# Projection item order (V transpose moved ahead of the first Q head) and the matching issue order on the scalar, vector, tensor and sync queues

A Trainium2 kernel in raw Bass, reviewed for correctness before it was run.

## The reference

~~~python
import numpy as np
import jax
import jax.numpy as jnp
def _softmax(x, axis=-1):
    return jax.nn.softmax(x, axis=axis)
def _gelu(x):
    return jax.nn.gelu(x, approximate=True)
def _silu(x):
    return jax.nn.silu(x)
def _sigmoid(x):
    return jax.nn.sigmoid(x)
def _layernorm(x, axis=-1, eps=1e-05):
    m = jnp.mean(x, axis=axis, keepdims=True)
    v = jnp.var(x, axis=axis, keepdims=True)
    return (x - m) / jnp.sqrt(v + eps)
def _scatter_add(tgt, idx, src, axis=0):
    return tgt.at[idx].add(src)
def _segment_sum(src, seg, n):
    return jax.ops.segment_sum(src, seg, n)
kernel_name = 'mk_prb_d1_jaxref_r8_002e7b'
def setup_inputs(seed: int=0):
    np.random.seed(seed)
    _w = jnp.asarray
    def _L0_attn_setup():
        import jax, jax.numpy as jnp
        import numpy as np
        D_MODEL = 512
        N_Q = 32
        N_KV = 8
        HD = 128
        SLIDE = 64
        def _gqa_swa_attention(q, k, v, slide):
            B, Hq, N, D = q.shape
            Hkv = k.shape[1]
            G = Hq // Hkv
            qg = q.reshape(B, Hkv, G, N, D)
            scale = 1.0 / jnp.sqrt(jnp.asarray(D, q.dtype))
            s = jnp.einsum('bhgnd,bhmd->bhgnm', qg, k) * scale
            i = jnp.arange(N)[:, None]
            j = jnp.arange(N)[None, :]
            mask = j <= i
            if slide > 0:
                mask = mask & (i - j < slide)
            s = jnp.where(mask[None, None, None], s, jnp.asarray(-jnp.inf, s.dtype))
            p = jax.nn.softmax(s, axis=-1)
            o = jnp.einsum('bhgnm,bhmd->bhgnd', p, v)
            return o.reshape(B, Hq, N, D)
        key = jax.random.key(seed)
        ks = jax.random.split(key, 5)
        std = 0.01
        x = jax.random.normal(ks[0], (2, 256, D_MODEL), dtype=jnp.float32)
        wq = jax.random.normal(ks[1], (N_Q * HD, D_MODEL), dtype=jnp.float32) * std
        wk = jax.random.normal(ks[2], (N_KV * HD, D_MODEL), dtype=jnp.float32) * std
        wv = jax.random.normal(ks[3], (N_KV * HD, D_MODEL), dtype=jnp.float32) * std
        wo = jax.random.normal(ks[4], (D_MODEL, N_Q * HD), dtype=jnp.float32) * std
        return {'x': x, 'wq': wq, 'wk': wk, 'wv': wv, 'wo': wo}
    _L0_attn_in = _L0_attn_setup()
    def _L0_ffn_setup():
        import jax, jax.numpy as jnp
        import numpy as np
        TOP_K = 2
        key = jax.random.key(seed)
        k0, k1, k2 = jax.random.split(key, 3)
        B, S, D, H, E = (4, 256, 512, 512, 8)
        sc = 1.0 / np.sqrt(D).astype(np.float32)
        x = jax.random.normal(k0, (B, S, D), dtype=jnp.float32)
        W_gate = jax.random.normal(k1, (D, E), dtype=jnp.float32) * sc
        b_gate = jnp.zeros((E,), dtype=jnp.float32)
        W_e = jax.random.normal(k2, (E, D, H), dtype=jnp.float32) * sc
        b_e = jnp.zeros((E, H), dtype=jnp.float32)
        return {'x': x, 'W_gate': W_gate, 'b_gate': b_gate, 'W_e': W_e, 'b_e': b_e}
    _L0_ffn_in = _L0_ffn_setup()
    _d = {'L0_attn_x': _L0_attn_in['x'], 'L0_attn_wq': _L0_attn_in['wq'], 'L0_attn_wk': _L0_attn_in['wk'], 'L0_attn_wv': _L0_attn_in['wv'], 'L0_attn_wo': _L0_attn_in['wo'], 'L0_ffn_W_gate': _L0_ffn_in['W_gate'], 'L0_ffn_b_gate': _L0_ffn_in['b_gate'], 'L0_ffn_W_e': _L0_ffn_in['W_e'], 'L0_ffn_b_e': _L0_ffn_in['b_e']}
    _x0 = _d['L0_attn_x']
    _d['L0_attn_x'] = jax.random.normal(jax.random.fold_in(jax.random.key(seed), 1), (2, 512, 512), dtype=_x0.dtype)
    del _x0
    return _d
def reference(L0_attn_x, L0_attn_wq, L0_attn_wk, L0_attn_wv, L0_attn_wo, L0_ffn_W_gate, L0_ffn_b_gate, L0_ffn_W_e, L0_ffn_b_e):
    def _L0_attn_ref(x, wq, wk, wv, wo):
        import jax, jax.numpy as jnp
        import numpy as np
        D_MODEL = 512
        N_Q = 32
        N_KV = 8
        HD = 128
        SLIDE = 64
        def _gqa_swa_attention(q, k, v, slide):
            B, Hq, N, D = q.shape
            Hkv = k.shape[1]
            G = Hq // Hkv
            qg = q.reshape(B, Hkv, G, N, D)
            scale = 1.0 / jnp.sqrt(jnp.asarray(D, q.dtype))
            s = jnp.einsum('bhgnd,bhmd->bhgnm', qg, k) * scale
            i = jnp.arange(N)[:, None]
            j = jnp.arange(N)[None, :]
            mask = j <= i
            if slide > 0:
                mask = mask & (i - j < slide)
            s = jnp.where(mask[None, None, None], s, jnp.asarray(-jnp.inf, s.dtype))
            p = jax.nn.softmax(s, axis=-1)
            o = jnp.einsum('bhgnm,bhmd->bhgnd', p, v)
            return o.reshape(B, Hq, N, D)
        B, N, _ = x.shape
        q = (x @ wq.T).reshape(B, N, N_Q, HD).transpose(0, 2, 1, 3)
        k = (x @ wk.T).reshape(B, N, N_KV, HD).transpose(0, 2, 1, 3)
        v = (x @ wv.T).reshape(B, N, N_KV, HD).transpose(0, 2, 1, 3)
        o = _gqa_swa_attention(q, k, v, SLIDE)
        o = o.transpose(0, 2, 1, 3).reshape(B, N, N_Q * HD)
        return o @ wo.T
    def _L0_ffn_ref(x, W_gate, b_gate, W_e, b_e):
        import jax, jax.numpy as jnp
        import numpy as np
        TOP_K = 2
        logits = x @ W_gate + b_gate
        _, top_idx = jax.lax.top_k(logits, TOP_K)
        y_all = jax.nn.relu(jnp.einsum('bsd,edh->bseh', x, W_e) + b_e)
        y = jnp.take_along_axis(y_all, top_idx[..., None], axis=2)
        return y.mean(axis=2)
    x = L0_attn_x
    xn = _layernorm(x, axis=-1)
    x = x + _L0_attn_ref(xn, L0_attn_wq, L0_attn_wk, L0_attn_wv, L0_attn_wo) + _L0_ffn_ref(xn, L0_ffn_W_gate, L0_ffn_b_gate, L0_ffn_W_e, L0_ffn_b_e)
    return x
_drawn_inputs = setup_inputs
def setup_inputs(seed=0):
    import zlib
    import numpy as np
    out = dict(_drawn_inputs(seed))
    spreads = {'L0_ffn_b_gate': (0.0, 0.1), 'L0_ffn_b_e': (0.0, 0.1)}
    factors = {'L0_attn_wq': 8.0, 'L0_attn_wk': 8.0, 'L0_attn_wv': 3.003, 'L0_attn_wo': 2.969}
    for name, (base, spread) in spreads.items():
        noise = np.random.default_rng([zlib.crc32(name.encode()), seed]).standard_normal(out[name].shape)
        drawn = base * np.exp(spread * noise) if base else spread * noise
        out[name] = jnp.asarray(drawn.astype(out[name].dtype))
    for name, factor in factors.items():
        out[name] = (out[name] * factor).astype(out[name].dtype)
    return out
~~~

## The kernel before

This version passed the check below.

Parts that the change does not touch are left out, as marked.

~~~python
import concourse.bass as bass
from concourse import mybir
from contextlib import ExitStack
P = 128
NB, NTOK, DM = 2, 512, 512
ROWS = NB * NTOK
T = ROWS // P
TB = NTOK // P
KC = DM // P
HD = 128
HG = 4
G = 8
E = 8
W = 64
NJ = NTOK // W
KCOLS = W + NTOK
MT = 2 * ROWS // P + E - 1
MP = -(-MT // G)
ML = MT - (G - 1) * MP
NEG = -3.0e38
EPS = 1e-5
ITEM = [("k", 0), ("v", 0), ("q", 0), ("t", 0), ("q", 1), ("q", 2), ("q", 3)]
NI = len(ITEM)
HI_COUNT = [sum(k != "v" for k, _ in ITEM[:i + 1]) for i in range(NI)]
NH = HI_COUNT[-1]
STEPS = T + 2
ITEMS = {0: [(1, 2), (1, 3)], 1: [(1, 4), (1, 5)], 3: [(1, 6)],
         5: [(2, 0), (2, 1)], 6: [(2, 2), (2, 3)], 7: [(2, 4)], 8: [(2, 5), (2, 6)], 9: [(3, 0), (3, 1)]}
ITEM_AHEAD = (1,)
Y_AHEAD = (2,)
X_STEP = {1: 0, 3: 1, 5: 2}
Y_STEP = {2: 0, 4: 1, 7: 2}
XG_BUF = [0, 1, 0]
CHUNKS = ["e0a", "e0b", "o0", "o1", "e1a", "e1b", "kv", "q0", "q1", "e2a", "e2b"]
SLOT = {"e0a": 0, "e0b": 1, "o0": 2, "o1": 3, "e1a": 0, "e1b": 1, "kv": 2, "q0": 3, "q1": 0, "e2a": 1, "e2b": 2}
FIRST = ["kv", "q0", "q1"]
NC, NF = len(CHUNKS), len(FIRST)
SUM_FIRST = [6, 7]
WARM = 40
FREE = 1
def chunks_of(last):
    return [c for c in CHUNKS if not (last and (c in FIRST or c in ("e2a", "e2b")))]
def tile_at(steps, step, last):
    c = steps.get(step)
    return None if c is None or (last and c >= ML) else c
def split_count(g, name, last=False):
    return NF + g * NC + chunks_of(last).index(name) + 1
def arrived(g, name, last=False):
    slot = SLOT[name]
    ahead = sum(SLOT[c] == slot for c in FIRST)
    a_pass = sum(SLOT[c] == slot for c in CHUNKS)
    order = chunks_of(last)
    return 16 * ahead + g * (16 * a_pass) + 16 * sum(SLOT[c] == slot for c in order[:order.index(name) + 1])
def build(nc, x, wq, wkv, wo, wg, bg, we, be, out):
    fp32, f32r, bf16 = mybir.dt.float32, mybir.dt.float32r, mybir.dt.bfloat16
    u32, i32 = mybir.dt.uint32, mybir.dt.int32
    ALU = mybir.AluOpType
    ACT = mybir.ActivationFunctionType
    AX = mybir.AxisListType
    SCALE = float(HD) ** -0.5
    xn_rows = nc.dram_tensor("xn_rows", (ROWS + P, DM), fp32, kind="Internal").ap()
    y_rows = nc.dram_tensor("y_rows", (ROWS + P, DM), fp32, kind="Internal").ap()
    NZ = 3
    ctx = ExitStack()
    with ctx:
        def sb(name, shape, dt=fp32):
            return ctx.enter_context(nc.sbuf_tensor(name, shape, dt))
        def pair(name, shape):
            return sb(name + "_hi", shape, f32r), sb(name + "_lo", shape, f32r)
        def sem(name):
            return ctx.enter_context(nc.semaphore(name))
        xT = pair("xT", [P, KC, ROWS])
        w_kv = pair("w_kv", [P, 2, KC, P])
        w_q = pair("w_q", [P, HG, KC, P])
        w_o = pair("w_o", [P, HG, DM])
        w_e = pair("w_e", [P, KC, DM])
        stage = sb("stage", [P, 4, 1024])
# ... lines 78 to 139 left out
        def bank(name):
            return ctx.enter_context(nc.psum_tensor(name, [P, 512], fp32))
        p_item = [bank("p_item0"), bank("p_item1")]
        p_scores = ctx.enter_context(nc.psum_tensor("p_scores", [P, 4, 2, P], fp32))
# ... lines 144 to 158 left out
        pad_kept = sem("pad_kept")
        lgT_mm, lgT_out, lg_mm, lg_read = sem("lgT_mm"), sem("lgT_out"), sem("lg_mm"), sem("lg_read")
        member_done, rank_mm, routed = sem("member_done"), sem("rank_mm"), sem("routed")
        tiles_done, lanes_done, table_mm, table_done = sem("tiles_done"), sem("lanes_done"), sem("table_mm"), sem("table_done")
        v_shifted = sem("v_shifted")
        item_mm, item_hi, item_out = sem("item_mm"), sem("item_hi"), sem("item_out")
        s_mm, s_masked, s_read, s_max = sem("s_mm"), sem("s_masked"), sem("s_read"), sem("s_max")
        p_exp, p_inv, p_norm = sem("p_exp"), sem("p_inv"), sem("p_norm")
        pt_mm, pt_hi, pt_lo = sem("pt_mm"), sem("pt_hi"), sem("pt_lo")
        o_mm, o_hi, o_lo = sem("o_mm"), sem("o_hi"), sem("o_lo")
        out_mm, out_acc = sem("out_mm"), sem("out_acc")
        idx_done = sem("idx_done")
        xg_in = [sem("xg_in0"), sem("xg_in1")]
        x_mm, x_hi, x_lo = sem("x_mm"), sem("x_hi"), sem("x_lo")
        y_mm, y_bias, y_relu = sem("y_mm"), sem("y_bias"), sem("y_relu")
        y_added = sem("y_added")
        summed, stored = sem("summed"), sem("stored")
        def F(a):
            return a.bitcast(fp32)
        def nth(g, half, i):
            return g * (2 * NI) + half * NI + i
        def items_in(step, last):
            return [(half, i) for half, i in ITEMS.get(step, []) if half == 1 or not last]
        def unit(g, u):
            return FREE + g * T + u
        def tile(g, c):
            return FREE + g * MP + c
        block = ctx.enter_context(nc.Block())
        @block.sync
        def _(sp):
            att = {"kv": lambda g: wkv[g, :, :], "q0": lambda g: wq[g, :, 0:1024], "q1": lambda g: wq[g, :, 1024:2048],
                   "o0": lambda g: wo[g, :, 0:1024], "o1": lambda g: wo[g, :, 1024:2048]}
            for t in range(T):
                sp.dma_start(acc[:, t, :], x[t * P:(t + 1) * P, :]).then_inc(x_in[t], 16)
                if t == TB - 1:
                    sp.dma_start(stage[:, SLOT["kv"], :], att["kv"](0)).then_inc(w_in[SLOT["kv"]], 16)
            sp.dma_start(wg_f[:, :, :], wg.rearrange("(k p) e -> p k e", p=P)).then_inc(small_in, 16)
            sp.dma_start(bg_b[:, :], bg.partition_broadcast(P)).then_inc(small_in, 16)
            for c in FIRST[1:]:
                sp.dma_start(stage[:, SLOT[c], :], att[c](0)).then_inc(w_in[SLOT[c]], 16)
            sp.wait_ge(cleared, 1)
            sp.dma_start(xn_rows[ROWS:ROWS + P, :], y[:, :]).then_inc(pad_kept, 16)
            for t in range(T):
                sp.wait_ge(ln_xn, t + 1)
                sp.dma_start(xn_rows[t * P:(t + 1) * P, :], ring[:, t % 4, :]).then_inc(xn_kept[t % 4], 16)
            def shift_v(g, half):
                b = half % 2
                sp.wait_ge(item_out, nth(g, half, 3) + 1)
                blocks = F(v_both)[:, b, :, :, :, :].rearrange("p h c o d -> p (h c) o d")
                sp.dma_start(blocks[W:P, :, 0, :], blocks[0:W, :, 1, :]).then_inc(v_shifted, 16)
                for h in range(2):
                    c = h * TB
                    sp.dma_start(blocks[0:W, c + 1:c + TB, 0, :], blocks[W:P, c:c + TB - 1, 1, :]).then_inc(v_shifted, 16)
            sp.wait_ge(consts, 1)
            shift_v(0, 0)
            sp.wait_ge(routed, 1)
            sp.wait_ge(table_mm, 1)
            def a_pass(g, last):
                order = chunks_of(last)
                for n, name in enumerate(order):
                    s = SLOT[name]
                    prev = [c for c in order[:n] if SLOT[c] == s]
                    sp.wait_ge(w_split, split_count(g, prev[-1], last) if prev else NF + g * NC)
                    if name[0] == "e":
                        c, half = int(name[1]), "ab".index(name[2])
                        if half == 0:
                            e = sp.value_load(expert[0:1, bass.ds(g * MP + c, 1)], min_val=0, max_val=E - 1)
                        src = we[bass.ds(e, 1), :, half * 1024:(half + 1) * 1024].rearrange("o p n -> (o p) n")
                        sp.dma_start(stage[:, s, :], src).then_inc(w_in[s], 16)
                        if half == 1:
                            sp.wait_ge(y_bias, tile(g, c))
                            sp.dma_start(be_b[:, :], be[bass.ds(e, 1), :].rearrange("o n -> (o n)").partition_broadcast(P)
                                         ).then_inc(be_in, 16)
                    else:
                        sp.dma_start(stage[:, s, :], att[name](g + 1 if name in FIRST else g)).then_inc(w_in[s], 16)
                    if name == "e1a":
                        shift_v(g, 1)
                if not last:
                    shift_v(g, 2)
            with sp.Fori(0, G - 1) as g:
                a_pass(g, False)
            a_pass(G - 1, True)
            sp.wait_ge(y_added, 16 * (NZ + MT))
            sp.wait_ge(w_split, split_count(G - 1, "e1b", True))
            for t in range(T):
                sp.dma_start(y_in[:, t, :], y_rows[t * P:(t + 1) * P, :]).then_inc(x_in[t], 16)
            for t in range(T):
                sp.wait_ge(summed, T if t in SUM_FIRST else len(SUM_FIRST) + t + 1)
                sp.wait_ge(out_acc, unit(G - 1, t + 1))
                sp.dma_start(out[t * P:(t + 1) * P, :], acc[:, t, :]).then_inc(stored, 16)
            sp.wait_ge(stored, 16 * T)
        @block.gpsimd
        def _(pool):
            pool.sem_inc(idx_done, FREE)
            chain = [0]
# ... lines 254 to 371 left out
        @block.scalar
        def _(act):
            for signal in (p_exp, pt_hi, o_hi, x_hi, y_relu):
                act.sem_inc(signal, FREE)
            hi_of = {"kv": w_kv[0][:, :, :, :].rearrange("p a k m -> p (a k m)")}
            for n in range(2):
                hi_of[f"q{n}"] = w_q[0][:, 2 * n:2 * n + 2, :, :].rearrange("p a k m -> p (a k m)")
                hi_of[f"o{n}"] = w_o[0][:, 2 * n:2 * n + 2, :].rearrange("p k m -> p (k m)")
                for c in range(MP):
                    hi_of[f"e{c}{'ab'[n]}"] = w_e[0][:, 2 * n:2 * n + 2, :].rearrange("p k m -> p (k m)")
            def hi(name, count):
                act.wait_ge(w_in[SLOT[name]], count)
                nc.scalar.copy(hi_of[name], stage[:, SLOT[name], :]).then_inc(w_hi, 1)
            def item(g, half, i):
                kind, n = ITEM[i]
                if kind == "v":
                    return
                b = half % 2
                act.wait_ge(item_mm, nth(g, half, i) + 1)
                src = p_item[(half * NI + i) % 2]
                if kind == "k":
                    nc.scalar.copy(kT[0][:, b, W:KCOLS], src[:, :]).then_inc(item_hi, 1)
                elif kind == "q":
                    nc.scalar.copy(qT[0][:, b, :, n, :],
                                   src[:, :].rearrange("p (j q) -> p j q", j=NJ)).then_inc(item_hi, 1)
                else:
                    nc.scalar.copy(v[0][:, b, :, 1, :],
                                   src[:, :].rearrange("p (j d) -> p j d", j=4)).then_inc(item_hi, 1)
            def root(half):
                act.wait_ge(ln_var, half + 1)
                at = slice(half * TB, (half + 1) * TB)
                nc.scalar.activation(sd[:, at], ve[:, at], ACT.Sqrt).then_inc(ln_sd, 1)
            def x_hi_half(t):
                act.wait_ge(ln_t, t + 1)
                nc.scalar.copy(xT[0][:, :, t * P:(t + 1) * P],
                               p_ln[t % 4][:, :].rearrange("p (k c) -> p k c", k=KC)).then_inc(ln_hi, 1)
            root(0)
            hi("kv", 16)
            for t in range(TB):
                x_hi_half(t)
            hi("q0", 16)
            hi("q1", 16)
            root(1)
            item(0, 0, 0)
            x_hi_half(4)
            x_hi_half(5)
            item(0, 0, 2)
            x_hi_half(6)
            x_hi_half(7)
            def logits_out(h):
                act.wait_ge(lgT_mm, h + 1)
                nc.scalar.copy(lgT[:, h * 512:(h + 1) * 512], p_logit[h]).then_inc(lgT_out, 1)
            logits_out(0)
            item(0, 0, 3)
            logits_out(1)
            for i in range(4, NI):
                item(0, 0, i)
            item(0, 1, 0)
            item(0, 1, 1)
            def a_pass(g, last):
                for s in range(STEPS):
                    mine = items_in(s, last)
                    ahead = int(s in ITEM_AHEAD)
                    for half, i in mine[:ahead]:
                        item(g, half, i)
                    if 1 <= s <= T:
                        act.wait_ge(pt_mm, unit(g, s))
                        nc.scalar.copy(pT[0][:, :, :, :].rearrange("p j h q -> p (j h q)"),
                                       p_pt[:, :]).then_inc(pt_hi, 1)
                    if s < T:
                        act.wait_ge(s_max, unit(g, s + 1))
                        for c in range(4):
                            e = nc.scalar.activation(pr[:, s % 2, c, :], pr[:, s % 2, c, :], ACT.Exp,
                                                     bias=nmax[:, s % 2, c:c + 1], scale=1.0,
                                                     accum_out=rsum[:, s % 2, c:c + 1])
                        e.then_inc(p_exp, 1)
                    for half, i in mine[ahead:]:
                        item(g, half, i)
                    if s == 0:
                        act.wait_ge(y_mm, tile(g, 0))
                        for name in ("e0a", "e0b"):
                            hi(name, arrived(g, name, last))
                        act.wait_ge(out_mm, unit(g, 0))
                        for name in ("o0", "o1"):
                            hi(name, arrived(g, name, last))
                    if s == 4 and not last:
                        for name in FIRST[1:]:
                            hi(name, arrived(g, name))
                    if tile_at(X_STEP, s, last) is not None:
                        act.wait_ge(x_mm, tile(g, X_STEP[s]) + 1)
                        nc.scalar.copy(xgT[0][:, :, :].rearrange("p k c -> p (k c)"), p_y[:, :]).then_inc(x_hi, 1)
                    if tile_at(Y_STEP, s, last) is not None:
                        c = Y_STEP[s]
                        act.wait_ge(y_bias, tile(g, c) + 1)
                        act.wait_ge(y_added, 16 * NZ + g * (16 * MP) + 16 * c)
                        nc.scalar.activation(y[:, :], p_y[:, :], ACT.Relu, scale=0.5).then_inc(y_relu, 1)
                    if 1 <= s <= T:
                        act.wait_ge(o_mm, unit(g, s))
                        nc.scalar.copy(oT[0][:, :, :].rearrange("p h (j q) -> p j h q", j=2),
                                       p_o[:, :].rearrange("p (j h q) -> p j h q", j=2, h=HG)).then_inc(o_hi, 1)
                    if s in (2, 4) and tile_at(Y_STEP, {2: 4, 4: 7}[s], last) is not None:
                        act.wait_ge(y_mm, tile(g, s // 2))
                        for name in (f"e{s // 2}a", f"e{s // 2}b"):
                            hi(name, arrived(g, name, last))
                    if s == 3 and not last:
                        act.wait_ge(item_mm, nth(g, 2, 0))
                        hi("kv", arrived(g, "kv"))
            with act.Fori(0, G - 1) as g:
                a_pass(g, False)
            a_pass(G - 1, True)
        @block.vector
        def _(dve):
# ... lines 484 to 490 left out
            def item(g, half, i):
                kind, n = ITEM[i]
                b = half % 2
                src = p_item[(half * NI + i) % 2]
                if kind == "v":
                    dve.wait_ge(item_mm, nth(g, half, i) + 1)
                    nc.vector.tensor_copy(vT[:, :], src[:, :]).then_inc(item_out, 1)
                    return
                dve.wait_ge(item_hi, g * (2 * NH) + half * NH + HI_COUNT[i])
                if kind == "k":
                    nc.vector.tensor_tensor(kT[1][:, b, W:KCOLS], src[:, :], F(kT[0])[:, b, W:KCOLS],
                                            ALU.subtract).then_inc(item_out, 1)
                elif kind == "q":
                    nc.vector.tensor_tensor(qT[1][:, b, :, n, :], src[:, :].rearrange("p (j q) -> p j q", j=NJ),
                                            F(qT[0])[:, b, :, n, :], ALU.subtract).then_inc(item_out, 1)
                else:
                    nc.vector.tensor_tensor(v[1][:, b, :, 1, :], src[:, :].rearrange("p (j d) -> p j d", j=4),
                                            F(v[0])[:, b, :, 1, :], ALU.subtract).then_inc(item_out, 1)
            def statistics(half):
                at = slice(half * TB, (half + 1) * TB)
                for t in range(half * TB, (half + 1) * TB):
                    dve.wait_ge(x_in[t], 16)
                    nc.vector.bn_stats(stats[:, t, :], acc[:, t, :]).then_inc(dve_chain, 1)
                    chain[0] += 1
                dve.wait_ge(dve_chain, chain[0])
                for t in range(half * TB, (half + 1) * TB):
                    ins = nc.vector.bn_aggr(mv[:, t, :], stats[:, t, :])
                link(ins)
                nc.vector.tensor_scalar(ve[:, at], mv[:, at, 1], EPS, None, ALU.add).then_inc(ln_var, 1)
                dve.wait_ge(ln_var, half + 1)
                dve.wait_ge(ln_sd, half + 1)
                link(nc.vector.reciprocal(rs[:, at], sd[:, at]))
                link(nc.vector.tensor_tensor(tmp[:, at], rs[:, at], rs[:, at], ALU.mult))
                link(nc.vector.tensor_tensor(tmp[:, at], tmp[:, at], ve[:, at], ALU.mult))
                link(nc.vector.tensor_scalar(tmp[:, at], tmp[:, at], -0.5, 1.5, ALU.mult, ALU.add))
                link(nc.vector.tensor_tensor(rs[:, at], rs[:, at], tmp[:, at], ALU.mult))
            def xn(t):
                if t >= 4:
                    dve.wait_ge(ln_t, t - 3)
                    dve.wait_ge(xn_kept[t % 4], 16)
                nc.vector.tensor_scalar(ring[:, t % 4, :], acc[:, t, :], mv[:, t, 0:1], rs[:, t:t + 1],
                                        ALU.subtract, ALU.mult).then_inc(ln_xn, 1)
            def xlo(t):
                dve.wait_ge(ln_hi, t + 1)
                at = slice(t * P, (t + 1) * P)
                nc.vector.tensor_tensor(xT[1][:, :, at], p_ln[t % 4][:, :].rearrange("p (k c) -> p k c", k=KC),
                                        F(xT[0])[:, :, at], ALU.subtract).then_inc(ln_lo, 1)
            statistics(0)
            for t in range(TB):
                xn(t)
            for t in range(TB):
                xlo(t)
            statistics(1)
            xn(4)
            item(0, 0, 0)
            xn(5)
            item(0, 0, 1)
            xlo(4)
            xn(6)
            xlo(5)
            xn(7)
            item(0, 0, 2)
            xlo(6)
            xlo(7)
            item(0, 0, 3)
            dve.wait_ge(lg_mm, 1)
            dve.wait_ge(small_in, 32)
            nc.vector.tensor_tensor(lg[:, :, :], p_y[:, 0:T * E].rearrange("p (t e) -> p t e", t=T),
                                    bg_b[:, :].unsqueeze(1).to_broadcast([P, T, E]), ALU.add).then_inc(lg_read, 1)
            dve.wait_ge(lg_read, 1)
            for t in range(T):
                ins = nc.vector.max(top[:, t, :], lg[:, t, :])
            link(ins)
            for t in range(T):
                ins = nc.vector.max_index(topi[:, t, :], top[:, t, :], lg[:, t, :])
            link(ins)
            link(nc.vector.tensor_copy(topf[:, :, :], topi[:, :, 0:2]))
            dve.wait_ge(consts, 1)
            for s in range(4):
                dve.wait_ge(xn_kept[s], 16 * (T // 4))
            dve.wait_ge(ln_t, T)
            n_tk = 2 * T
            def over(a, n, m):
                return a.unsqueeze(2).to_broadcast([P, n, m])
            def row(a, n, m):
                return a.unsqueeze(1).to_broadcast([P, n, m])
            link(nc.vector.tensor_tensor(is_top, row(iota_e[:, :], n_tk, E),
                                         over(topf[:, :, :].rearrange("p t k -> p (t k)"), n_tk, E), ALU.is_equal))
            by_k = is_top.rearrange("p (t k) e -> p t k e", k=2)
            nc.vector.tensor_tensor(member[:, :, :], by_k[:, :, 0, :], by_k[:, :, 1, :],
                                    ALU.add).then_inc(member_done, 1)
            item(0, 0, 4)
            dve.wait_ge(rank_mm, 1)
            ahead = p_out[:, 0:T * E].rearrange("p (t o e) -> p t o e", t=T, o=1).to_broadcast([P, T, 2, E])
            link(nc.vector.tensor_tensor(prod.rearrange("p (t k) e -> p t k e", k=2), by_k, ahead, ALU.mult))
            nc.vector.tensor_tensor(cmp_n, over(p_out[:, T * E:T * E + E], E, 8), row(steps[:, :], E, 8), ALU.is_gt)
            link(nc.vector.tensor_reduce(rank[:, :], prod, AX.X, ALU.add))
            nc.vector.tensor_reduce(tiles_e[:, :], cmp_n, AX.X, ALU.add)
            link(nc.vector.tensor_tensor(cmp_q, over(rank[:, :], n_tk, 7), row(steps[:, 1:8], n_tk, 7), ALU.is_ge))
            nc.vector.tensor_tensor(prod_e, before[:, :, :], row(tiles_e[:, :], E, E), ALU.mult)
            link(nc.vector.tensor_reduce(rfull[:, :], cmp_q, AX.X, ALU.add))
            nc.vector.scalar_tensor_tensor(pos[:, :], rfull[:, :], float(-P), rank[:, :], ALU.mult, ALU.add)
            link(nc.vector.tensor_reduce(tile0[:, :], prod_e, AX.X, ALU.add))
            item(0, 0, 5)
            nc.vector.tensor_tensor(prod2, is_top, row(tile0[:, :], n_tk, E), ALU.mult)
            link(nc.vector.tensor_tensor(tile1[:, :], tile0[:, :], tiles_e[:, :], ALU.add))
            nc.vector.tensor_tensor(cmp_t, over(iota_t[:, :], MT, E), row(tile1[:, :], MT, E), ALU.is_ge)
            link(nc.vector.tensor_reduce(rtile[:, :], prod2, AX.X, ALU.add))
            link(nc.vector.tensor_reduce(expert_f[:, :], cmp_t, AX.X, ALU.add))
            nc.vector.tensor_scalar(expert[:, :], expert_f[:, :], float(E - 1), None, ALU.min).then_inc(routed, 1)
            link(nc.vector.tensor_tensor(in_tile[:, :], rtile[:, :], rfull[:, :], ALU.add))
            nc.vector.tensor_tensor(is_tile, row(iota_t[:, :], n_tk, MT), over(in_tile[:, :], n_tk, MT), ALU.is_equal)
# ... lines 603 to 611 left out
            def add_out(g, u, last):
                dve.wait_ge(out_mm, unit(g, u + 1))
                if last and u in SUM_FIRST:
                    dve.wait_ge(summed, SUM_FIRST.index(u) + 1)
                nc.vector.tensor_tensor(acc[:, u, :], p_out[:, :], acc[:, u, :], ALU.add).then_inc(out_acc, 1)
            def a_pass(g, last):
                for s in range(STEPS):
                    mine = items_in(s, last)
                    ahead = int(s in ITEM_AHEAD)
                    for half, i in mine[:ahead]:
                        item(g, half, i)
                    if s < T:
# ... lines 624 to 641 left out
                    if 1 <= s <= T:
                        dve.wait_ge(pt_hi, unit(g, s))
                        nc.vector.tensor_tensor(pT[1][:, :, :, :].rearrange("p j h q -> p (j h q)"), p_pt[:, :],
                                                F(pT[0])[:, :, :, :].rearrange("p j h q -> p (j h q)"),
                                                ALU.subtract).then_inc(pt_lo, 1)
                    for half, i in mine[ahead:1]:
                        item(g, half, i)
                    sum_first = s > TB and not mine
                    if sum_first:
                        add_out(g, s - 2, last)
                    if s < T:
                        dve.wait_ge(p_exp, unit(g, s + 1))
                        nc.vector.reciprocal(rinv[:, :], rsum[:, s % 2, :]).then_inc(p_inv, 1)
                        dve.wait_ge(p_inv, unit(g, s + 1))
                        nc.vector.tensor_tensor(pr[:, s % 2, :, :], pr[:, s % 2, :, :], over(rinv[:, :], 4, P),
                                                ALU.mult).then_inc(p_norm, 1)
                    for half, i in mine[1:]:
                        item(g, half, i)
                    if tile_at(X_STEP, s, last) is not None:
                        dve.wait_ge(x_hi, tile(g, X_STEP[s]) + 1)
                        nc.vector.tensor_tensor(xgT[1][:, :, :].rearrange("p k c -> p (k c)"), p_y[:, :],
                                                F(xgT[0])[:, :, :].rearrange("p k c -> p (k c)"),
                                                ALU.subtract).then_inc(x_lo, 1)
                    if tile_at(Y_STEP, s, last) is not None:
                        c = Y_STEP[s]
                        dve.wait_ge(y_mm, tile(g, c) + 1)
                        dve.wait_ge(be_in, g * (16 * MP) + 16 * (c + 1))
                        nc.vector.tensor_tensor(p_y[:, :], p_y[:, :], be_b[:, :], ALU.add).then_inc(y_bias, 1)
                    if s >= 2 and not sum_first:
                        add_out(g, s - 2, last)
                    if 1 <= s <= T:
                        dve.wait_ge(o_hi, unit(g, s))
                        nc.vector.tensor_tensor(oT[1][:, :, :].rearrange("p h (j q) -> p j h q", j=2),
                                                p_o[:, :].rearrange("p (j h q) -> p j h q", j=2, h=HG),
                                                F(oT[0])[:, :, :].rearrange("p h (j q) -> p j h q", j=2),
                                                ALU.subtract).then_inc(o_lo, 1)
            with dve.Fori(0, G - 1) as g:
                a_pass(g, False)
            a_pass(G - 1, True)
        @block.tensor
        def _(pe):
            for signal in (s_mm, pt_mm, o_mm, out_mm, x_mm, y_mm):
                pe.sem_inc(signal, FREE)
            def product(out_ap, terms):
                n = 0
                for (ah, al), (bh, bl) in terms:
                    for a, b in ((ah, bh), (ah, bl), (al, bh)):
                        n += 1
                        ins = nc.tensor.matmul(out_ap, a, b, start=(n == 1), stop=(n == 3 * len(terms)))
                return ins
            def cut(halves, *index):
                return halves[0][index], halves[1][index]
            A = slice(None)
            def item(g, half, i, last=False):
                kind, n = ITEM[i]
                b = half % 2
                dst = p_item[(half * NI + i) % 2]
                if i == 0 and half in (0, 2):
                    pe.wait_ge(w_split, 1 if half == 0 else split_count(g, "kv"))
                if i == 2 and half in (0, 2):
                    pe.wait_ge(w_split, 2 if half == 0 else split_count(g, "q0"))
                if i == 5 and half in (0, 2):
                    pe.wait_ge(w_split, NF if half == 0 else split_count(g, "q1"))
                if half != 0 or i >= 2:
                    pe.wait_ge(item_out, nth(g, half, i - 1))
                if kind == "t":
                    for c in range(TB):
                        ins = nc.tensor.transpose(dst[:, c * P:(c + 1) * P], vT[:, c * P:(c + 1) * P], ident[:, :])
                else:
                    w, m = {"k": (w_kv, 0), "v": (w_kv, 1), "q": (w_q, n)}[kind]
                    ins = product(dst[:, :], [(cut(w, A, m, k, A), cut(xT, A, k, slice(b * NTOK, (b + 1) * NTOK)))
                                              for k in range(KC)])
                ins.then_inc(item_mm, 1)
            def x_transposed(t):
                pe.wait_ge(ln_xn, t + 1)
                if t >= 4:
                    pe.wait_ge(ln_lo, t - 3)
                for k in range(KC):
                    ins = nc.tensor.transpose(p_ln[t % 4][:, k * P:(k + 1) * P], ring[:, t % 4, k * P:(k + 1) * P],
                                              ident[:, :])
                ins.then_inc(ln_t, 1)
            pe.wait_ge(ident_made, 1)
            for _ in range(WARM):
                nc.tensor.transpose(p_item[1][:, 0:P], ident[:, :], ident[:, :])
            for t in range(TB):
                x_transposed(t)
            for _ in range(WARM // 4):
                nc.tensor.transpose(p_item[1][:, 0:P], ident[:, :], ident[:, :])
            pe.wait_ge(ln_lo, TB)
            item(0, 0, 0)
            item(0, 0, 1)
            x_transposed(4)
            x_transposed(5)
            item(0, 0, 2)
            x_transposed(6)
            x_transposed(7)
            def logits(h):
                pe.wait_ge(ln_lo, (h + 1) * TB)
                for k in range(KC):
                    for n, a in enumerate(xT):
                        ins = nc.tensor.matmul(p_logit[h], xgT[0][:, k, :], a[:, k, h * 512:(h + 1) * 512],
                                               start=(k + n == 0), stop=(k + n == KC))
                ins.then_inc(lgT_mm, 1)
            pe.wait_ge(wg_done, 1)
            logits(0)
            item(0, 0, 3)
            logits(1)
            for t in range(T):
                pe.wait_ge(lgT_out, t // TB + 1)
                ins = nc.tensor.matmul(p_y[:, t * E:(t + 1) * E], lgT[:, t * P:(t + 1) * P], fold[:, :],
                                       start=True, stop=True)
            ins.then_inc(lg_mm, 1)
            item(0, 0, 4)
            pe.wait_ge(member_done, 1)
            for t in range(T - 1):
                n = T - 1 - t
                nc.tensor.matmul(p_out[:, (t + 1) * E:T * E], ones[:, :],
                                 member[:, t:t + 1, :].to_broadcast([P, n, E]), start=(t == 0), stop=False,
                                 skip_group_check=True)
            nc.tensor.matmul(p_out[:, 0:T * E], below[:, :], member[:, :, :].rearrange("p t e -> p (t e)"),
                             start=False, stop=True, skip_group_check=True)
            for t in range(T):
                ins = nc.tensor.matmul(p_out[:, T * E:T * E + E], ones[:, :], member[:, t, :],
                                       start=(t == 0), stop=(t == T - 1), skip_group_check=True)
            ins.then_inc(rank_mm, 1)
            for i in range(5, NI):
                item(0, 0, i)
            item(0, 1, 0)
            item(0, 1, 1)
            pe.wait_ge(lanes_done, 3)
            for a in range(2 * T):
                ins = nc.tensor.matmul(p_out[:, P:P + 2 * MT], is_lane[:, a, :],
                                       row_parts[:, a, :, :].rearrange("p h i -> p (h i)"),
                                       start=(a == 0), stop=(a == 2 * T - 1), skip_group_check=True)
            ins.then_inc(table_mm, 1)
            def expert(g, s, last):
                if tile_at(Y_STEP, s, last) is not None:
                    c = Y_STEP[s]
                    pe.wait_ge(w_split, split_count(g, f"e{c}b", last))
                    pe.wait_ge(x_lo, tile(g, c) + 1)
                    product(p_y[:, :], [(cut(xgT, A, k, A), cut(w_e, A, k, A)) for k in range(KC)]).then_inc(y_mm, 1)
            def a_pass(g, last):
                for s in range(STEPS):
                    mine = items_in(s, last)
                    ahead = int(s in ITEM_AHEAD)
                    for half, i in mine[:ahead]:
                        item(g, half, i)
                    if s < T:
                        b, t = divmod(s, TB)
                        pe.wait_ge(item_out, nth(g, 1 + b, 0))
                        pe.wait_ge(s_read, unit(g, s))
                        if s == 0:
                            pe.wait_ge(consts, 1)
# ... lines 795 to 805 left out
                    if 1 <= s <= T:
# ... lines 807 to 811 left out
                        ins.then_inc(pt_mm, 1)
                    late = len(mine) - int(s in ITEM_AHEAD)
                    for half, i in mine[ahead:late]:
                        item(g, half, i)
                    if tile_at(X_STEP, s, last) is not None:
# ... lines 817 to 858 left out
def kernel(**inputs):
# ... lines 860 to 879 left out
    args = [nc.dram_tensor(f"in_{n}", v.shape, mybir.dt.from_np(v.dtype), kind="ExternalInput").ap()
            for n, v in a.items()]
    args.append(nc.dram_tensor("out_0", (ROWS, DM), mybir.dt.float32, kind="ExternalOutput").ap())
# ... lines 883 to 886 left out
~~~

## The change

The change moves the V transpose item `("t", 0)` directly behind the V projection, so the transposed V is ready earlier and its shifting DMAs can start sooner. Item indices in `shift_v` and in the `w_split` wait for `q0` follow the new order. The preamble issues items 2 and 3 together ahead of the last two x transposes. ScalarE also evacuates the first item of step 0 before that step's exponentials, through the new `OUT_AHEAD`.

~~~diff
--- before.py
+++ after.py
@@ -18,16 +18,17 @@
 MP = -(-MT // G)
 ML = MT - (G - 1) * MP
 NEG = -3.0e38
 EPS = 1e-5
-ITEM = [("k", 0), ("v", 0), ("q", 0), ("t", 0), ("q", 1), ("q", 2), ("q", 3)]
+ITEM = [("k", 0), ("v", 0), ("t", 0), ("q", 0), ("q", 1), ("q", 2), ("q", 3)]
 NI = len(ITEM)
 HI_COUNT = [sum(k != "v" for k, _ in ITEM[:i + 1]) for i in range(NI)]
 NH = HI_COUNT[-1]
 STEPS = T + 2
 ITEMS = {0: [(1, 2), (1, 3)], 1: [(1, 4), (1, 5)], 3: [(1, 6)],
          5: [(2, 0), (2, 1)], 6: [(2, 2), (2, 3)], 7: [(2, 4)], 8: [(2, 5), (2, 6)], 9: [(3, 0), (3, 1)]}
 ITEM_AHEAD = (1,)
+OUT_AHEAD = (0, 1)
 Y_AHEAD = (2,)
 X_STEP = {1: 0, 3: 1, 5: 2}
 Y_STEP = {2: 0, 4: 1, 7: 2}
 XG_BUF = [0, 1, 0]
@@ -202,9 +203,9 @@
                 sp.wait_ge(ln_xn, t + 1)
                 sp.dma_start(xn_rows[t * P:(t + 1) * P, :], ring[:, t % 4, :]).then_inc(xn_kept[t % 4], 16)
             def shift_v(g, half):
                 b = half % 2
-                sp.wait_ge(item_out, nth(g, half, 3) + 1)
+                sp.wait_ge(item_out, nth(g, half, 2) + 1)
                 blocks = F(v_both)[:, b, :, :, :, :].rearrange("p h c o d -> p (h c) o d")
                 sp.dma_start(blocks[W:P, :, 0, :], blocks[0:W, :, 1, :]).then_inc(v_shifted, 16)
                 for h in range(2):
                     c = h * TB
@@ -415,24 +416,24 @@
             item(0, 0, 0)
             x_hi_half(4)
             x_hi_half(5)
             item(0, 0, 2)
+            item(0, 0, 3)
             x_hi_half(6)
             x_hi_half(7)
             def logits_out(h):
                 act.wait_ge(lgT_mm, h + 1)
                 nc.scalar.copy(lgT[:, h * 512:(h + 1) * 512], p_logit[h]).then_inc(lgT_out, 1)
             logits_out(0)
-            item(0, 0, 3)
             logits_out(1)
             for i in range(4, NI):
                 item(0, 0, i)
             item(0, 1, 0)
             item(0, 1, 1)
             def a_pass(g, last):
                 for s in range(STEPS):
                     mine = items_in(s, last)
-                    ahead = int(s in ITEM_AHEAD)
+                    ahead = int(s in OUT_AHEAD)
                     for half, i in mine[:ahead]:
                         item(g, half, i)
                     if 1 <= s <= T:
                         act.wait_ge(pt_mm, unit(g, s))
@@ -547,13 +548,13 @@
             item(0, 0, 1)
             xlo(4)
             xn(6)
             xlo(5)
+            item(0, 0, 2)
             xn(7)
-            item(0, 0, 2)
+            item(0, 0, 3)
             xlo(6)
             xlo(7)
-            item(0, 0, 3)
             dve.wait_ge(lg_mm, 1)
             dve.wait_ge(small_in, 32)
             nc.vector.tensor_tensor(lg[:, :, :], p_y[:, 0:T * E].rearrange("p (t e) -> p t e", t=T),
                                     bg_b[:, :].unsqueeze(1).to_broadcast([P, T, E]), ALU.add).then_inc(lg_read, 1)
@@ -697,9 +698,9 @@
                 b = half % 2
                 dst = p_item[(half * NI + i) % 2]
                 if i == 0 and half in (0, 2):
                     pe.wait_ge(w_split, 1 if half == 0 else split_count(g, "kv"))
-                if i == 2 and half in (0, 2):
+                if i == 3 and half in (0, 2):
                     pe.wait_ge(w_split, 2 if half == 0 else split_count(g, "q0"))
                 if i == 5 and half in (0, 2):
                     pe.wait_ge(w_split, NF if half == 0 else split_count(g, "q1"))
                 if half != 0 or i >= 2:
@@ -732,8 +733,9 @@
             item(0, 0, 1)
             x_transposed(4)
             x_transposed(5)
             item(0, 0, 2)
+            item(0, 0, 3)
             x_transposed(6)
             x_transposed(7)
             def logits(h):
                 pe.wait_ge(ln_lo, (h + 1) * TB)
@@ -743,9 +745,8 @@
                                                start=(k + n == 0), stop=(k + n == KC))
                 ins.then_inc(lgT_mm, 1)
             pe.wait_ge(wg_done, 1)
             logits(0)
-            item(0, 0, 3)
             logits(1)
             for t in range(T):
                 pe.wait_ge(lgT_out, t // TB + 1)
                 ins = nc.tensor.matmul(p_y[:, t * E:(t + 1) * E], lgT[:, t * P:(t + 1) * P], fold[:, :],
~~~

## The check

The check is the build for the chip, then a run in the instruction-level simulator with its race detector on. The run must end, and the outputs must be finite and agree with the reference within bounds. The ways it can end:

A. it passes
B. a data race: two accesses to the same memory (SBUF, PSUM or DRAM) that nothing orders, a PSUM bank conflict among them
C. a semaphore race: a wait that different increments can meet, or an increment or clear that is not ordered with a wait and can change what the wait sees
D. deadlock or hang: instructions wait on each other for ever, whether the build finds the cycle, the simulator stops, or the run times out
E. NaN or inf turns up in an output or on the way
F. wrong values: finite, but they differ from the reference by more than the check allows
G. a read of memory that was never written or still holds another tile's data, or an access out of bounds
H. the build refuses the kernel: no space, an operand or instruction that the hardware rules do not allow, or a check of the builder such as low-precision accumulation
I. the chip stops the program with an error

## The review, before the run

**vT, written by VectorE and read by TensorE (least trusted).** The "v" item ends in `nc.vector.tensor_copy(vT[:, :], src[:, :]).then_inc(item_out, 1)`. The "t" item then reads it with `nc.tensor.transpose(dst[:, c * P:(c + 1) * P], vT[:, c * P:(c + 1) * P], ident[:, :])`. The only wait on `item_out` in TensorE's `item` is `pe.wait_ge(item_out, nth(g, half, i - 1))`. For item n that requires n-1 completions, so items 0 to n-2 are out. This is the two-bank reuse rule for `p_item`, and it does not state that the preceding item is out.

- Before: t had index 3 and waited for 2. That covers k and v, so vT was ordered by the same wait.
- After: t has index 2 and waits for `nth(0, 0, 1)` = 1. That covers k only. The vT copy raises the count to 2, so the wait is one short.

Another path could still order the two, so the waits before `item(0, 0, 2)` need checking.
- TensorE runs `item(0, 0, 1)`, `x_transposed(4)`, `x_transposed(5)`, then `item(0, 0, 2)`.
- `x_transposed(5)` waits `ln_xn` >= 6 and `ln_lo` >= 2.
- VectorE runs `xn(4)`, `item(0, 0, 0)`, `xn(5)`, `item(0, 0, 1)`. The sixth `ln_xn` comes from `xn(5)`, ahead of the vT copy.
- `ln_lo` had already reached 4 before item 0.
- The `w_split` wait now belongs to i == 3 and says nothing about vT.

No chain leads from the copy to the transposes.

Timing does not save it. By the Trainium skill's VectorE page, a PSUM-source copy of 512 fp32 costs about (120 + 512)/0.96 = 658 ns. It can start when `xn(5)` is done, if item 1's matmuls have finished. TensorE then has only four transposes before it reads vT, so the two may overlap. If the read came first, vT would still be unwritten.

The pattern repeats in the loop. `item(g, 1, 2)` waits for 14g + 8, while the half-1 vT copy makes the count 14g + 9.

**vT, write after read.** The next "v" copy waits on its own `item_mm`, which follows the earlier transposes in TensorE order. Safe.

**p_item banks.** Item n waits until n-2 is out. Indices and parity are unchanged. Safe.

**item_hi counts.** `HI_COUNT` is recomputed as 1, 1, 2, 3, 4, 5, 6. ScalarE and VectorE both visit items in index order. Safe.

**w_split for q0.** The wait moved to `i == 3`, the new index of q0; t needs no weights. The `q1` wait at i == 5 still precedes head 2. Safe.

**shift_v.** `nth(g, half, 2) + 1` is completion of t, whose VectorE part already waited on ScalarE's high part. Items (1, 2) and (2, 2) are still in steps 0 and 6, so v is replaced in the same steps as before. Safe.

**Preamble deadlock.** `x_transposed(7)` needs `xn(7)`, which now follows VectorE's item 2. That needs ScalarE's item 2, then TensorE's item 2, which is issued before `x_transposed(6)`. VectorE's item 3 precedes `xlo(6)`, and ScalarE's item 3 precedes `x_hi_half(6)`. TensorE's item 3 needs only `item_out` >= 2 and `w_split` >= 2. No cycle.

**OUT_AHEAD at step 0.** ScalarE waits for `item_mm` of (1, 2) before the exponentials. TensorE issues it after the step-0 scores without needing `p_exp`. VectorE drains that item before it waits for `p_exp`. No cycle.

**logits.** Item 3 no longer stands between `logits(0)` and `logits(1)`; the `ln_lo` and `lgT_out` waits still order them.

**Shapes, dtypes, space, numerics.** Operands and allocations are unchanged, and the sums are the same.

The race detector should report the unordered vT write and read. An uninitialised or NaN read is the next most likely report, if the transposes actually get there first.

A 4%, B 82%, C 1%, D 2%, E 4%, F 2%, G 4%, H 1%, I 0%

Forecast: B

## The result

The version failed with a data race.

~~~text
RaceCondition: Single-core race (core 0)
READ(vT) without proper synchronization with prior op WRITE(vT) which is DVE instruction #40, but this READ is only synchronized with DVE instructions through #39.
Prior Instruction I-1109 : DVE TensorCopy wait:S[item_mm]>=2 out=[dt.float32@vT_set:[[512, 128], [1, 512]]] in=[dt.float32@p_item1_set:[[512, 128], [1, 512]]]  update:S[item_out]++1
Current Instruction I-1738 :  PE Matmult wait:S[item_out]>=1 out=[dt.float32@p_item0_set:[[512, 128], [1, 128]]] in=[dt.float32@ident_set:[[128, 128], [1, 128]], dt.float32@vT_set:[[512, 128], [1, 128]]] start_tensor_calc=True stop_tensor_calc=True is_transpose=True tile_size=(128, 128) tile_position=(0, 0) 
~~~

## The repair

A later version passed the same check. Against the failing version:

~~~diff
--- before.py
+++ after.py
@@ -698,19 +698,19 @@
                 b = half % 2
                 dst = p_item[(half * NI + i) % 2]
                 if i == 0 and half in (0, 2):
                     pe.wait_ge(w_split, 1 if half == 0 else split_count(g, "kv"))
                 if i == 3 and half in (0, 2):
                     pe.wait_ge(w_split, 2 if half == 0 else split_count(g, "q0"))
                 if i == 5 and half in (0, 2):
                     pe.wait_ge(w_split, NF if half == 0 else split_count(g, "q1"))
                 if half != 0 or i >= 2:
-                    pe.wait_ge(item_out, nth(g, half, i - 1))
+                    pe.wait_ge(item_out, nth(g, half, i if kind == "t" else i - 1))
                 if kind == "t":
                     for c in range(TB):
                         ins = nc.tensor.transpose(dst[:, c * P:(c + 1) * P], vT[:, c * P:(c + 1) * P], ident[:, :])
                 else:
                     w, m = {"k": (w_kv, 0), "v": (w_kv, 1), "q": (w_q, n)}[kind]
                     ins = product(dst[:, :], [(cut(w, A, m, k, A), cut(xT, A, k, slice(b * NTOK, (b + 1) * NTOK)))
                                               for k in range(KC)])
                 ins.then_inc(item_mm, 1)
             def x_transposed(t):
~~~

## Why

**The fault.** The "v" and "t" items share the SBUF buffer `vT`. VectorE fills it with `nc.vector.tensor_copy(vT[:, :], src[:, :]).then_inc(item_out, 1)`, and TensorE reads it with `nc.tensor.transpose(dst[:, c * P:(c + 1) * P], vT[:, c * P:(c + 1) * P], ident[:, :])`. The only `item_out` wait in TensorE's `item` was `pe.wait_ge(item_out, nth(g, half, i - 1))`. That line is written for the two `p_item` banks: item i may overwrite its bank once item i-2 is out.

With the old `ITEM`, "t" had index 3. It waited for `nth(0, 0, 2)` = 2, which counts k and v. The bank wait therefore ordered `vT` as well, only because one item stood between "v" and "t".

The change makes `ITEM` begin `("k", 0), ("v", 0), ("t", 0)`. "t" now has index 2 and waits for `nth(0, 0, 1)` = 1. That is k's increment; the `vT` copy makes it 2.

**How the message arises.** The flagged copy waits `S[item_mm]>=2`, reads `p_item1` and writes `vT`: it is item 1. The flagged Matmult has `is_transpose=True`, waits `S[item_out]>=1`, reads `vT` and writes `p_item0`: it is item 2, bank 0.

TensorE runs `item(0, 0, 1)`, `x_transposed(4)`, `x_transposed(5)`, `item(0, 0, 2)`. `x_transposed(5)` waits `ln_xn` >= 6, which `xn(5)` supplies. In VectorE's order `xn(5)` stands directly before `item(0, 0, 1)`.

The printed VectorE instructions can be counted from one:
- `statistics(0)` issues 14, reaching 14.
- Four `xn` reach 18 and four `xlo` reach 22.
- `statistics(1)` reaches 36.
- `xn(4)`, `item(0, 0, 0)` and `xn(5)` reach 39.
- The `vT` copy is 40.

This matches "only synchronized with DVE instructions through #39" and "DVE instruction #40", provided the lines left out at the head of the VectorE block add no counted instruction and waits are not counted.

**The repair.** One line changes: `pe.wait_ge(item_out, nth(g, half, i if kind == "t" else i - 1))`. For "t" the first wait becomes `nth(0, 0, 2)` = 2. In the printed code only VectorE's `item` raises `item_out`, in item order, so a count of 2 means that the copy has completed. The larger count also includes the old bank rule. All other kinds keep `i - 1`.

This is a cure: the wait for "t" now covers the item directly before it, so it no longer needs another item between "v" and "t". It also applies to every half and trip.

In the preamble it adds no cycle: VectorE's `item(0, 0, 1)` stands before its `item(0, 0, 2)`, its own wait is for TensorE's item 1, which TensorE issued earlier, and the printed VectorE instructions before it wait for no later TensorE item. For the loop the evidence is that the repaired version passed.

The rest of the change is not in the repair and so stands in the version that passed: `OUT_AHEAD`, the new index in `shift_v`, the `i == 3` wait for `q0`, and the moved preamble calls. None of it caused the failure.

**Not settled.** The message names one race. In the loop, half 1's "t" waited for 14g + 8 while its copy makes 14g + 9, so that wait was also one short. Whether waits in the left-out TensorE lines would have ordered those trips is not shown. The message labels the copy "Prior" and the transpose "Current"; it does not show that a chip would run them in that order, or what values would have come out.

## On a chip

Yes, it could do harm: the Trainium skill's page "Trainium Architecture — The Big Picture" says that engines run in parallel and synchronise only through semaphores, and the shown code has no wait that orders this copy before the first transposes of `vT`. If TensorE reads first, V is transposed from memory not yet written, or in later use from older contents, and the attention output is wrong; nothing in the shown code would detect it. Whether the timing on a chip would actually lose the race is not run.

## The review in hindsight

The review found the fault and chose the right letter. The deciding step was to read the `item_out` wait as a bank-reuse rule, "it does not state that the preceding item is out", and to put numbers in: 2 before, 1 after, with the copy itself making 2. It then looked for another chain through `ln_xn`, `ln_lo` and `w_split`. It found that the sixth `ln_xn` comes from `xn(5)`, just ahead of the copy, which is where the tool says the ordering ends.

One step is right about its counts but, read as a claim of a second race, goes further than its evidence. "The pattern repeats in the loop" rests on the counts 14g + 8 and 14g + 9 alone. The one-short wait is certain, but the review did not look there for a second ordering path, as it did for the preamble, and part of TensorE's loop body is left out.

## What to carry to other kernels

When a list of work items is reordered, list every buffer that passes from one item to another and recompute the wait before each reader, and before each write that reuses the buffer, with the new indices. A wait written for double-buffered banks covers items up to i-2, so a consumer placed directly after its producer is not covered by it. Before calling a race, search the reader's earlier waits for another chain to the writer; here it ended one instruction short. Tie the wait to the kind of item that has the dependence, as the repair does, and check that its count includes the producer.
